# A change to a kernel

A Trainium2 kernel in raw Bass. Each change is traced through the code before it is run; then its result is given, and at the end why.

## The inputs

The reference program's inputs, by name, type and shape:

~~~text
x: float32 [2, 1024, 256]
ctx_1024: float32 [2, 154, 256]
fside_Bx16xSxS2_0: float32 [2, 16, 1024, 154]
mask_Bx16xSxS2_bk1: bool [2, 16, 1024, 154]
L0_attn_W_to: float32 [128, 256]
L0_attn_log_decay: float32 [64]
L0_attn_frequencies: float32 [64]
L0_attn_W_from: float32 [256, 128]
L0_attn_ln1_g: float32 [256]
L0_attn_ln1_b: float32 [256]
L0_attn_ln3_g: float32 [256]
L0_attn_ln3_b: float32 [256]
L0_attn_W_ffn1: float32 [1024, 256]
L0_attn_b_ffn1: float32 [1024]
L0_attn_W_ffn2: float32 [256, 1024]
L0_attn_b_ffn2: float32 [256]
L0_xattn_Wq: float32 [256, 256]
L0_xattn_bq: float32 [256]
L0_xattn_Wk: float32 [256, 256]
L0_xattn_bk: float32 [256]
L0_xattn_Wv: float32 [256, 256]
L0_xattn_bv: float32 [256]
L0_xattn_Wo: float32 [256, 256]
L0_xattn_bo: float32 [256]
L0_ffn_w1: float32 [1024, 256]
L0_ffn_conv_w: float32 [1024, 1, 3]
L0_ffn_conv_b: float32 [1024]
L0_ffn_w2: float32 [256, 1024]
L1_attn_Q: float32 [64, 256, 16]
L1_attn_K: float32 [64, 256, 16]
L1_attn_V: float32 [64, 256, 16]
L1_attn_W: float32 [256, 64, 16]
L1_xattn_q_weights: float32 [256, 16, 64]
L1_xattn_k_weights: float32 [256, 16, 64]
L1_xattn_v_weights: float32 [256, 16, 64]
L1_xattn_g_weights: float32 [256, 16, 64]
L1_xattn_g_bias: float32 [16, 64]
L1_xattn_o_weights: float32 [16, 64, 256]
L1_xattn_o_bias: float32 [256]
L1_ffn_w_gate: float32 [768, 256]
L1_ffn_w_up: float32 [768, 256]
L1_ffn_w_down: float32 [256, 768]
~~~

## The kernel

This version passes the check below. Parts that the changes do not touch are left out, as marked.

~~~python
from contextlib import ExitStack
import numpy as np
import concourse.bass as bass
from concourse import mybir
F32 = mybir.dt.float32
F32R = mybir.dt.float32r
BF16 = mybir.dt.bfloat16
U8 = mybir.dt.uint8
ALU = mybir.AluOpType
ACT = mybir.ActivationFunctionType
AX = mybir.AxisListType
P = 128
B, S, D = 2, 1024, 256
N = B * S
NT = N // P
BT = S // P
# ... lines 17 to 22 left out
EC = 8
# ... lines 24 to 40 left out
        self.eng, self.sem, self.met = eng, signal, {}
    def wait_ge(self, name, value):
        if value > self.met.get(name, 0):
            self.met[name] = value
            self.eng.wait_ge(self.sem(name), value)
class Order:
    def __init__(self):
        self.steps, self.number, self.count = [], {}, {}
    def add(self, *steps):
        for step in steps:
            kind = step[0]
            self.count[kind] = self.count.get(kind, 0) + 1
            self.number[step] = self.count[kind]
            self.steps.append(step)
    def at(self, *step):
        return self.number[step]
# ... lines 57 to 67 left out
def weave(first, second, lead=0, spare=0, heavy=1, cost=1.0):
    n, m = len(first), len(second)
    spent = lambda j: min(j, heavy) * cost + max(0, j - heavy)
    i = j = 0
    while i < n or j < m:
        if j >= m or (i < n and (i - lead) * spent(m) <= spent(j) * (n - spare - lead)):
            yield first[i]
            i += 1
        else:
            yield second[j]
            j += 1
class Kernel:
    pass
def rows(x, n=P):
    return bass.AP(x.tensor, x.offset, [[0, n], [1, x.shape[-1]]])
def lane_of(L, T):
    return {0: T % LANES, 1: T // BT, 2: T // BT, 3: 2 + T // BT, 4: T % WIDE, 5: T % LANES, 6: 0, 7: T % LANES}[L]
def turn_room(k, L, T):
    if ("turn", L, T) in k.room:
        return k.room["turn", L, T]
    return 7 - lane_of(L, T), "ln.put", k.turn_before.get((L, T), 0)
def net_half(L, T):
    return D if L == 4 else T // BT * D if L in (1, 2, 5) else 0
def norm_chain(L, T):
    if L:
        yield ("r", L, T)
    yield ("stats", L, T)
    yield ("aggr", L, T)
    yield ("unit", L, T)
    if L not in (3, 7):
        yield ("turn", L, T)
        yield ("put", L, T)
    if L == 7:
        yield ("store", T)
def norm_vector(e, w, k):
    sem, at = k.sem, k.order.at
    def src(L, T):
        return k.xt(T) if L == 0 else k.r4[:, lane_of(L, T), :]
    def stats(L, T):
        if L:
            w.wait_ge("ln.r", at("r", L, T))
        e.bn_stats(k.st6[:, lane_of(L, T), :], src(L, T)).then_inc(sem("ln.stats"), 1)
    def aggr(L, T):
        w.wait_ge("ln.stats", at("stats", L, T))
        e.bn_aggr(k.mv[:, lane_of(L, T), :], k.st6[:, lane_of(L, T), :]).then_inc(sem("ln.aggr"), 1)
    def unit(L, T):
        lane = lane_of(L, T)
        w.wait_ge("ln.rstd", at("aggr", L, T))
        if L in (0, 1):
# ... lines 117 to 119 left out
        dst = k.xs4[:, lane, :] if L in (0, 1, 7) else k.xt(T)
        e.tensor_scalar(dst, src(L, T), k.mv[:, lane, 0:1], k.rstd[:, lane, 1:2], ALU.subtract, ALU.mult).then_inc(sem("ln.unit"), 1)
    return {"stats": stats, "aggr": aggr, "unit": unit}
def norm_pool(e, w, k):
    sem, at = k.sem, k.order.at
    def aggr(L, T):
        rs = k.rstd[:, lane_of(L, T), :]
        w.wait_ge("ln.aggr", at("aggr", L, T))
        e.tensor_scalar(rs[:, 0:1], k.mv[:, lane_of(L, T), 1:2], 1e-5, None, ALU.add).then_inc(sem("ln.eps"), 1)
        w.wait_ge("ln.eps", at("aggr", L, T))
        e.tensor_tensor(rs[:, 1:2], rs[:, 0:1], k.neghalf[:, :], ALU.pow).then_inc(sem("ln.rstd"), 1)
    return {"aggr": aggr}
def norm_tensor(e, w, k):
    sem, at = k.sem, k.order.at
    def turn(L, T):
        lane = lane_of(L, T)
        w.wait_ge("ln.unit", at("unit", L, T))
# ... lines 137 to 144 left out
def norm_scalar(e, w, k):
    sem, at = k.sem, k.order.at
    def put(L, T):
        bank, half = turn_room(k, L, T)[0], net_half(L, T)
        w.wait_ge("ln.turn", at("turn", L, BT + T % BT if L in (1, 2) else T))
        if L in (0, 1):
            g = 4 * L
            for c in range(DC):
                m = e.activation(k.XT[:, c, T * P:(T + 1) * P], k.PS[:, bank, half + c * P:half + (c + 1) * P], ACT.Identity,
                                 scale=k.lnc[:, g + c:g + c + 1], bias=k.lnc[:, g + 2 + c:g + 3 + c])
        else:
            m = e.copy(k.XT[:, :, T * P:(T + 1) * P], k.PS[:, bank, half:half + D].rearrange("p (c q) -> p c q", c=DC))
        m.then_inc(sem("ln.put"), 1)
    return {"put": put}
def flips_tensor(e, w, k):
    sem = k.sem
    def flip(n):
        kind, srcs, dst, bank, by = k.flips[n]
# ... lines 163 to 178 left out
        if kind in ("qk", "v"):
            w.wait_ge("load." + kind, 32 if kind == "qk" else 16)
            w.wait_ge("t1.hb", EC * NT // 4)
            w.wait_ge("t1.tap", vector_chunk(NT // 4, 0))
            w.wait_ge("t1.xqT", NT // 2)
# ... lines 184 to 187 left out
        if ("flip", n) in k.room:
            w.wait_ge(*k.room["flip", n][1:])
        else:
            for name in ("scalar", "vector"):
                w.wait_ge("flip." + name, k.flip_free[n][name])
        ps, rows_, width = flip_space(k, n)
        idn = k.identb if kind in ("w1i", "w2i") else k.ident
        for q, x in enumerate(srcs):
            m = e.transpose(ps[0:width, q * rows_:(q + 1) * rows_], x, idn[0:rows_, 0:rows_])
        m.then_inc(sem("flip.turn"), 1)
    return {"flip": flip}
def flip_space(k, n):
    kind, srcs, dst, bank, by = k.flips[n]
    bank = k.room.get(("flip", n), (bank,))[0]
    return k.PS[:, bank, :] if srcs[0].dtype == F32 else k.PS[:, bank, :].bitcast(BF16), srcs[0].shape[0], srcs[0].shape[1]
def flip_source(k, n):
    kind, srcs, dst, bank, by = k.flips[n]
    ps, rows_, width = flip_space(k, n)
    src = ps[0:width, 0:len(srcs) * rows_]
    return dst, src.rearrange("p (h v) -> p h v", v=16) if kind in ("x0q", "x0k") else src
def flips_scalar(e, w, k):
    sem, at = k.sem, k.order.at
    def flip(n):
        if k.flips[n][4] != "scalar":
            return
        dst, src = flip_source(k, n)
        w.wait_ge("flip.turn", at("flip", n))
        if k.flips[n][0] == "x0q":
            e.mul(dst, src, 0.25).then_inc(sem("flip.scalar"), 1)
        else:
            e.copy(dst, src).then_inc(sem("flip.scalar"), 1)
    return {"flip": flip}
def flips_vector(e, w, k):
    sem, at = k.sem, k.order.at
    def flip(n):
        if k.flips[n][4] != "vector":
            return
        dst, src = flip_source(k, n)
        w.wait_ge("flip.turn", at("flip", n))
        e.tensor_copy(dst, src).then_inc(sem("flip.vector"), 1)
    return {"flip": flip}
def opening_tiles(k, sb, sc):
# ... lines 230 to 245 left out
    k.wj = sb("wj", [P, EC * D], scope=sc)
# ... lines 247 to 252 left out
    k.wr = [sb("t1", [P, EC * D], scope=sc), sb("t2", [P, DC * EC * P], scope=sc)]
    k.wi = [sb("t1i", [P, EC * D], BF16, scope=sc), sb("t2i", [P, DC * EC * P], BF16, scope=sc)]
def opening_order(k):
    o = k.order
    k.flip_of("spectral", [k.wt[:, 0:P], k.wt[:, P:D]], k.wtT[:, :, :].rearrange("p c f -> p (c f)"), 6, "vector")
    k.flip_of("spectral", [k.wf[:, c, :] for c in range(2)], k.wfT[:, :], 5, "vector")
    o.add(("open",))
    o.add(("flip", 0), ("flip", 1))
# ... lines 261 to 267 left out
def opening_sync(e, w, k):
    sem, a = k.sem, k.a
    def open_():
# ... lines 271 to 279 left out
        e.dma_start(k.wr[0][:, :].rearrange("p (c d) -> p c d", c=EC), a["L0_ffn_w1"].rearrange("(c p) d -> p c d", p=P)).then_inc(sem("load.ternary"), 16)
# ... lines 281 to 283 left out
def opening_scalar(e, w, k):
    sem, a = k.sem, k.a
    def open_():
        e.dma_start(k.b2r[:, :], rows(a["L0_attn_b_ffn2"])).then_inc(sem("load.spectral"), 16)
        for n, name in enumerate(("ln1_g", "ln1_b", "ln3_g", "ln3_b")):
            e.dma_start(k.lnc[:, 2 * n:2 * n + 2], a["L0_attn_" + name].rearrange("(c p) -> p c", p=P)).then_inc(sem("load.spectral"), 16)
        e.dma_start(k.b1c[:, :], a["L0_attn_b_ffn1"].rearrange("(c p) -> p c", p=P)).then_inc(sem("load.spectral"), 16)
        for b in range(B):
            for n, name in enumerate(("log_decay", "frequencies")):
# ... lines 293 to 296 left out
        for n, name in enumerate(("bq", "bk")):
# ... lines 298 to 311 left out
def opening_vector(e, w, k):
    sem = k.sem
# ... lines 314 to 348 left out
    def coefficients():
# ... lines 350 to 352 left out
        for dst, col in ((first[:, :, :, 0], 8), (first[:, :, :, 3], 8), (second[:, :, :, 0], 12), (second[:, :, :, 3], 7)):
            e.tensor_scalar(dst, dst, k.par[:, col:col + 1], None, ALU.add)
    return {"open": open_, "spectrum": spectrum, "coefficients": coefficients}
def opening_pool(e, w, k):
    sem = k.sem
# ... lines 358 to 376 left out
    sem = k.sem
# ... lines 378 to 385 left out
def recurrence_order(k):
    o = k.order
    for d in range(DC):
        for h in range(2):
            k.flip_of("ffn", [k.w1[:, c, d * P:(d + 1) * P] for c in range(4 * h, 4 * h + 4)], k.W1T[:, d, h * 512:(h + 1) * 512], 3 + h, "scalar")
    for n, j in enumerate(range(0, 8, 2)):
        k.flip_of("ffn", [k.w2[:, c, q * P:(q + 1) * P] for q in (j, j + 1) for c in range(2)],
                  k.W2T[:, j:j + 2, :].rearrange("p q d -> p (q d)"), 1 + n % 2, "scalar")
    first = list(range(2, len(k.flips)))
    for b in range(B):
        k.flip_of("context", [k.cm[:, b, c * P:(c + 1) * P] for c in range(DC)], k.ctxT[:, :, b * S2:b * S2 + P], 6 + b, "scalar")
# ... lines 397 to 436 left out
    for n, T in enumerate(k.near_tiles):
        needs["n.query", T] = [("put", 2, T)] + ([("r", 3, k.near_tiles[n - 2])] if n > 1 else [])
# ... lines 439 to 463 left out
        self.o, self.needs, self.steps = o, needs, iter(steps)
        self.take()
    def take(self):
        self.left, self.step = next(self.steps, (0, None))
    def offer(self, passed):
        while self.step and all(s in self.o.number for s in self.needs.get(self.step, ())):
# ... lines 470 to 477 left out
def network_chain(t):
    pair = [b * BT + t for b in range(B)]
    def norm(L, gap):
        for kind, wait in (("r", gap), ("stats", 0), ("aggr", 0), ("unit", 5), ("turn", 0), ("put", 0)):
# ... lines 482 to 491 left out
def recurrence_vector(e, w, k):
    sem, at = k.sem, k.order.at
    def tern_scale():
        w.wait_ge("aside", 1)
        e.tensor_scalar(k.wsc[:, 2:4], k.PS[:, 0, 0:2], 1.0 / (D * EC * P), 1e-5, ALU.mult, ALU.max).then_inc(sem("tern.factor"), 1)
# ... lines 497 to 517 left out
    def r(L, T):
# ... lines 519 to 521 left out
        else:
            w.wait_ge("net.down", at("down", 1, t))
            w.wait_ge("net.bias", at("down", b, t))
        e.scalar_tensor_tensor(k.r4[:, b, :], k.PS[:, 0, b * D:(b + 1) * D], 0.1, k.xt(T), ALU.mult, ALU.add).then_inc(sem("ln.r"), 1)
    return {"tern_scale": tern_scale, "tern_inverse": tern_inverse, "rec": rec, "carry": carry, "r12": r}
def recurrence_tensor(e, w, k):
    sem, at = k.sem, k.order.at
# ... lines 529 to 537 left out
    def from_(b, t):
        w.wait_ge("rec.out", t + 1)
        if t:
            w.wait_ge("ln.put", at("put", 2, BT + t - 1))
        e.matmul(k.PS[:, 0, b * D:(b + 1) * D], k.zs[:, b, :], k.wfT[:, :], start=True, stop=True).then_inc(sem("net.from"), 1)
    def up(t, j):
        for b in range(B):
            w.wait_ge("ln.put", at("put", 1, b * BT + t))
# ... lines 546 to 556 left out
def recurrence_scalar(e, w, k):
    sem, at = k.sem, k.order.at
# ... lines 559 to 570 left out
    def tern_round():
        w.wait_ge("tern.factor", 2)
        for n in range(2):
            e.activation(k.wr[n][:, :], k.wr[n][:, :], ACT.Identity, scale=k.wsc[:, 4 + n:5 + n], bias=k.magic[:, 0:1]).then_inc(sem("tern.scalar"), 1)
    def tern_int():
        for n in range(2):
            w.wait_ge("tern.clip", n + 1)
            e.activation(k.wi[n][:, :], k.wr[n][:, :], ACT.Identity, bias=k.magic[:, 1:2]).then_inc(sem("tern.scalar"), 1)
    def up(t, j):
# ... lines 580 to 582 left out
        e.activation(k.hT[:, j, :, :].rearrange("p b q -> p (b q)"), k.PS[:, j % 2, 0:B * P], ACT.Gelu, bias=k.b1c[:, j:j + 1]).then_inc(sem("net.gelu"), 1)
# ... lines 584 to 593 left out
def recurrence_pool(e, w, k):
    sem, at = k.sem, k.order.at
# ... lines 596 to 605 left out
    def r(L, T):
        if L == 1:
            w.wait_ge("ln.r", at("r", L, T))
            e.tensor_tensor(k.xt(T), k.xt(T), k.r4[:, T // BT, :], ALU.add).then_inc(sem("net.added"), 1)
    def down(b, t):
        w.wait_ge("net.added", at("down", b, t))
        e.tensor_tensor(k.xt(b * BT + t), k.xt(b * BT + t), k.b2s[:, :], ALU.add).then_inc(sem("net.bias"), 1)
# ... lines 613 to 640 left out
def near_sums(T):
    yield 24, ("n.mix", T)
    yield 8, ("n.spread", T)
# ... lines 644 to 647 left out
    yield 1, ("stats", 3, T)
    yield 1, ("aggr", 3, T)
    yield 5, ("unit", 3, T)
def near_tensor(e, w, k):
    sem, at, PS = k.sem, k.order.at, k.PS
    def key(m):
        w.wait_ge("flip.scalar", k.x0flipped)
# ... lines 655 to 664 left out
    def query(T):
        n = at("n.query", T)
        w.wait_ge("ln.put", at("put", 2, T))
# ... lines 668 to 674 left out
    def score(T, part):
        n, b = at("n.query", T), T // BT
# ... lines 677 to 692 left out
    def turned(T):
        n, b = at("n.query", T), T // BT
# ... lines 695 to 705 left out
    def mix(T):
        n, b = at("n.query", T), T // BT
# ... lines 708 to 717 left out
    def spread(T):
# ... lines 719 to 722 left out
        y.then_inc(sem("n.spread"), 1)
# ... lines 724 to 735 left out
    return {"n.key": key, "n.value": value, "n.query": query, "n.score": score, "n.peak": peak, "n.turned": turned, "n.mix": mix, "n.spread": spread, "n.back": back, "n.out": out}
def near_scalar(e, w, k):
    sem, at, PS = k.sem, k.order.at, k.PS
    def key(m):
        w.wait_ge("n.key", m + 1)
        w.wait_ge("x0.ones", 1)
        e.activation(k.nkT[:, m, :, 0:S2], PS[:, m, 0:B * S2].rearrange("p (b s) -> p b s", b=B), ACT.Identity, bias=k.x0col[:, 4 + m:5 + m]).then_inc(sem("n.k"), 1)
    def queries(n):
        for m in range(4):
            y = e.activation(k.nqT[:, n % 2, m, :], PS[:, 2 + n % 2, m * P:(m + 1) * P], ACT.Identity, bias=k.x0qs[:, m:m + 1])
# ... lines 746 to 764 left out
    def mix(T):
        n = at("n.query", T)
        w.wait_ge("n.mix", n)
        w.wait_ge("n.spread", n - 1)
# ... lines 769 to 775 left out
def near_vector(e, w, k):
    sem, at, PS = k.sem, k.order.at, k.PS
# ... lines 778 to 786 left out
    def top(T, part):
# ... lines 788 to 790 left out
        for j in range(4):
            if part:
                dst, src = k.nnm[:, 3, j, 0:1], PS[:, 4 + j, 0:S2]
            else:
                dst, src = k.nnm[:, 0:3, j, 0], PS[:, 4 + j, 0:3 * S2].rearrange("p (m s) -> p m s", m=3)
            e.tensor_reduce(dst, src, AX.X, ALU.max, negate=True).then_inc(sem("n.max"), 1)
    def normal(T):
        n = at("n.query", T)
        own = PS[:, 2 + n % 2, :].rearrange("p (h v) -> p h v", v=32)
        w.wait_ge("n.spread", n)
# ... lines 801 to 810 left out
def near_pool(e, w, k):
    sem, at = k.sem, k.order.at
    def out(T):
        w.wait_ge("ln.put", at("put", 2, T))
        e.tensor_tensor(k.xt(T), k.xt(T), k.x0bo[:, :], ALU.add).then_inc(sem("n.offset"), 1)
    return {"n.out": out}
def ternary_tiles(k, sb, sc):
    k.hb = sb("hb", [P, B, EC, S + 2], scope=sc)
    k.cw = sb("cw", [P, EC, 4], scope=sc)
    k.s1 = sb("s1", [P, 2, 4, 4], scope=sc)
    k.s2 = sb("s2", [P, 2, 4, 4], scope=sc)
    k.tqT = sb("tqT", [P, 2, DC, 512], scope=sc)
    k.cv = sb("cv", [P, RING, 512], scope=sc)
    k.cd = sb("cd", [P, 2, 3, P], scope=sc)
    k.hs = sb("hs", [P, 2, 512, EC], scope=sc)
    k.mxt = sb("mxt", [P, 512], scope=sc)
    k.dg = sb("dg", [P, 4, P], scope=sc)
    k.rsb = sb("rsb", [P, 512], scope=sc)
    k.hm_ = sb("hm_", [P, WIDE, P, EC], scope=sc)
    k.hq = sb("hq", [P, WIDE, P, EC], BF16, scope=sc)
RING = 9
def by_tensor(j):
    return j % 4 == 3
def vector_chunk(u, j):
    return EC * 3 // 4 * u + j - j // 4
def vector_silu(n):
    u, r = divmod(n, EC * 3 // 4)
    return EC * u + r + r // 3 + 1
# ... lines 839 to 890 stand in the diff
def ternary_vector(e, w, k):
    sem, at, PS = k.sem, k.order.at, k.PS
    def small(name, u, s, src, weight):
        e.tensor_reduce(s[:, 0, :], src, AX.X, ALU.max, apply_absolute_value=True).then_inc(sem(name), 1)
        w.wait_ge(name, 5 * u + 1)
        e.tensor_scalar(s[:, 0, :], s[:, 0, :], 1e-5, None, ALU.max).then_inc(sem(name), 1)
        w.wait_ge(name, 5 * u + 2)
        e.reciprocal(s[:, 1, :], s[:, 0, :]).then_inc(sem(name), 1)
        e.tensor_scalar(s[:, 3, :], s[:, 0, :], weight, 1.0 / 127.0, ALU.mult, ALU.mult).then_inc(sem(name), 1)
        w.wait_ge(name, 5 * u + 3)
        e.tensor_scalar(s[:, 2, :], s[:, 1, :], 127.0, None, ALU.mult).then_inc(sem(name), 1)
    def steps1(u):
        small("t1.small", u, k.s1[:, u % 2, :, :], k.X[:, 4 * u * D:4 * (u + 1) * D].rearrange("p (t d) -> p t d", t=4), k.wsc[:, 2:3])
    def round1(T):
        w.wait_ge("t1.scale", T + 1)
        e.tensor_scalar(k.xs4[:, T % 4, :], k.xs4[:, T % 4, :], MAGIC, k.s1[:, T // 4 % 2, 3, T % 4:T % 4 + 1], ALU.subtract, ALU.mult).then_inc(sem("t1.round"), 1)
    def diagonals():
        w.wait_ge("load.ternary", 64)
        for q in range(2):
            for n in range(3):
                y = e.tensor_scalar(k.cd[:, q, n, :], k.ident[:, :], k.cw[:, 4 * q + 3, n:n + 1], None, ALU.mult)
        y.then_inc(sem("t2.diagonals"), 1)
    def conv(u, j):
        if by_tensor(j):
            return
        n = vector_chunk(u, j)
        y = k.cv[:, n % RING, :]
        w.wait_ge("zero", 3)
        w.wait_ge("t1.tap", n + 1)
        e.scalar_tensor_tensor(y, tap(k, u, j, 0), k.cw[:, j, 0:1], y, ALU.mult, ALU.add).then_inc(sem("t2.taps"), 1)
        w.wait_ge("t2.taps", 2 * n + 1)
        if u % 2 == 0:
            w.wait_ge("t1.hb", EC * (u + 1) + j + 1)
        e.scalar_tensor_tensor(y, tap(k, u, j, 2), k.cw[:, j, 2:3], y, ALU.mult, ALU.add).then_inc(sem("t2.taps"), 1)
    def most(u):
        w.wait_ge("t2.silu", EC * (u + 1))
        w.wait_ge("t2.across", u)
        e.tensor_reduce(k.mxt[:, :], k.hs[:, u % 2, :, :], AX.X, ALU.max, apply_absolute_value=True).then_inc(sem("t2.max"), 1)
    def steps2(u):
        w.wait_ge("t2.across", u + 1)
        small("t2.small", u, k.s2[:, u % 2, :, :], PS[:, 3, :].rearrange("p (t q) -> p t q", t=4), k.wsc[:, 3:4])
    def diag(u):
        w.wait_ge("t2.small", 5 * (u + 1))
        w.wait_ge("t2.spread", u)
        inverse = bass.AP(k.s2, (u % 2 * 4 + 2) * 4, [[32, P], [1, 4], [0, P]])
        e.tensor_tensor(k.dg[:, :, :], bass.AP(k.ident, 0, [[P, P], [0, 4], [1, P]]), inverse, ALU.mult).then_inc(sem("t2.diag"), 1)
    def scale2(T):
        u, q = T // 4, T % 4
        w.wait_ge("t2.rsb", u + 1)
        w.wait_ge("t2.round", T - 1)
        e.tensor_tensor(k.hm_[:, T % 2, :, :], k.hs[:, u % 2, q * P:(q + 1) * P, :], bass.AP(k.rsb, q * P, [[512, P], [1, P], [0, EC]]), ALU.mult).then_inc(sem("t2.scale"), 1)
    def round2(T):
        w.wait_ge("t2.scale", T + 1)
        w.wait_ge("t2.mm", T - 1)
        e.tensor_scalar(k.hq[:, T % 2, :, :], k.hm_[:, T % 2, :, :], MAGIC, MAGIC, ALU.add, ALU.subtract).then_inc(sem("t2.round"), 1)
    def r(L, T):
        w.wait_ge("t2.mm", T + 1)
        e.scalar_tensor_tensor(k.r4[:, T % 2, :], PS[:, 4 + T % 2, 0:D], k.s2[:, T // 4 % 2, 3, T % 4:T % 4 + 1], k.xt(T), ALU.mult, ALU.add).then_inc(sem("ln.r"), 1)
    return {"t1.steps": steps1, "t1.round": round1, "t2.diagonals": diagonals, "t2.conv": conv, "t2.max": most, "t2.steps": steps2, "t2.diag": diag, "t2.scale": scale2, "t2.round": round2, "r4": r}
def tap(k, u, j, n):
    return k.hb[:, u // 2, j, u % 2 * 512 + n:u % 2 * 512 + n + 512]
def ternary_tensor(e, w, k):
    sem, at, PS = k.sem, k.order.at, k.PS
    def turn1(u, hf):
        w.wait_ge("t1.round", 4 * u + 2 * hf + 2)
        w.wait_ge("t1.xqT", at("t1.turn", u, hf) - 1)
        for c in range(DC):
            for q in range(2):
                m = e.transpose(PS[:, 2, (2 * c + q) * P:(2 * c + q + 1) * P], k.xs4[:, 2 * hf + q, c * P:(c + 1) * P], k.ident[:, :])
        m.then_inc(sem("t1.turn"), 1)
    def mm1(u, j):
        n = EC * u + j + 1
        w.wait_ge("t1.xqT", 2 * u + 2)
        if n > 2:
            w.wait_ge("t1.hb", n - 2)
            before = divmod(n - 3, EC)
            if not by_tensor(before[1]):
                w.wait_ge("t1.tap", vector_chunk(*before) + 1)
        for c in range(DC):
            m = e.matmul(PS[:, n % 2, :], k.w1f[:, c, j * P:(j + 1) * P], k.tqT[:, u % 2, c, :], start=c == 0, stop=c == DC - 1)
        m.then_inc(sem("t1.mm"), 1)
    def conv(u, j):
        if not by_tensor(j):
            return
        w.wait_ge("zero", 3)
        w.wait_ge("t2.diagonals", 1)
        w.wait_ge("t1.hb", EC * (u + (u + 1) % 2) + j + 1)
        w.wait_ge("t2.silu", EC * (u - 1) + j + 1)
        for n in range(3):
            m = e.matmul(PS[:, 6 + j // 4, :], k.cd[:, j // 4, n, :], tap(k, u, j, n), start=n == 0, stop=n == 2)
        m.then_inc(sem("t2.conv"), 1)
    def across(u):
        w.wait_ge("t2.max", u + 1)
        w.wait_ge("t2.rsb", u)
        for q in range(4):
            m = e.transpose(PS[:, 3, q * P:(q + 1) * P], k.mxt[:, q * P:(q + 1) * P], k.ident[:, :])
        m.then_inc(sem("t2.across"), 1)
    def spread(u):
        w.wait_ge("t2.diag", u + 1)
        e.matmul(PS[:, 3, :], k.ones[:, :], k.dg[:, :, :].rearrange("p t q -> p (t q)"), start=True, stop=True).then_inc(sem("t2.spread"), 1)
    def mm2(T):
        w.wait_ge("t2.round", T + 1)
        if T >= 2:
            w.wait_ge("ln.put", at("put", 4, T - 2))
        for j in range(EC):
            m = e.matmul(PS[:, 4 + T % 2, 0:D], k.hq[:, T % 2, :, j], k.w2i[:, j, :], start=j == 0, stop=j == EC - 1)
        m.then_inc(sem("t2.mm"), 1)
    return {"t1.turn": turn1, "t1.mm": mm1, "t2.conv": conv, "t2.across": across, "t2.spread": spread, "t2.mm": mm2}
def ternary_scalar(e, w, k):
    sem, at, a, PS = k.sem, k.order.at, k.a, k.PS
    def taps():
        e.dma_start(k.cw[:, :, 0:3], a["L0_ffn_conv_w"].rearrange("(c p) o t -> p c (o t)", p=P)).then_inc(sem("load.ternary"), 16)
        e.dma_start(k.cw[:, :, 3], a["L0_ffn_conv_b"].rearrange("(c p) -> p c", p=P)).then_inc(sem("load.ternary"), 16)
    def scale1(T):
        u = T // 4
        w.wait_ge("t1.small", 5 * (u + 1))
        if u:
            w.wait_ge("t1.turn", at("t1.turn", u - 1, T % 4 // 2))
        e.activation(k.xs4[:, T % 4, :], k.xt(T), ACT.Identity, scale=k.s1[:, u % 2, 2, T % 4:T % 4 + 1], bias=k.magic[:, 0:1]).then_inc(sem("t1.scale"), 1)
    def turn1(u, hf):
        w.wait_ge("t1.turn", at("t1.turn", u, hf))
        if u >= 2:
            w.wait_ge("t1.mm", EC * (u - 1))
        e.copy(k.tqT[:, u % 2, :, hf * 256:(hf + 1) * 256], PS[:, 2, :].rearrange("p (c q) -> p c q", c=DC)).then_inc(sem("t1.xqT"), 1)
    def mm1(u, j):
        n = EC * u + j + 1
        w.wait_ge("load.ternary", 64)
        w.wait_ge("t1.mm", n)
        e.copy(tap(k, u, j, 1), PS[:, n % 2, :]).then_inc(sem("t1.hb"), 1)
        if by_tensor(j):
            return
        v = vector_chunk(u, j)
# ... lines 1023 to 1029 stand in the diff
        if by_tensor(j):
            w.wait_ge("t2.conv", 2 * u + j // 4 + 1)
            e.activation(dst, PS[:, 6 + j // 4, :], ACT.Silu, bias=k.cw[:, j, 3:4]).then_inc(sem("t2.silu"), 1)
        else:
            v = vector_chunk(u, j)
            w.wait_ge("t2.taps", 2 * v + 2)
            e.activation(dst, k.cv[:, v % RING, :], ACT.Silu).then_inc(sem("t2.silu"), 1)
    def spread(u):
# ... lines 1038 to 1044 stand in the diff
        e.memset(k.hb[:, :, :, 0:S + 2:S + 1], 0.0).then_inc(sem("zero"), 1)
    return {"taps": taps}
def causal_tiles(k, sb, sc, inner):
    k.YT = sb("YT", [P, HP, S], scope=sc)
    k.WzT = sb("WzT", [P, HP, D], scope=sc)
    k.fsrc = sb("fsrc", [P, 3 * IC * D], scope=sc)
    k.fraw = {n: k.fsrc[:, i * IC * D:(i + 1) * IC * D] for i, n in enumerate(("gate", "up", "down"))}
    k.fam = sb("fam", [P, 3, IC * D // 32], scope=sc)
    k.fs = sb("fs", [P, 3, IC * D // 32], scope=sc)
    k.wqkv = [sb(f"w{n}T", [P, DC, H * 64], scope=inner) for n in "qkv"]
    for n, (kind, srcs, dst, bank, by) in enumerate(k.flips):
        if kind in ("qk", "v"):
            k.flips[n] = (kind, srcs, k.wqkv[dst[0]][:, dst[1], dst[2] * 512:(dst[2] + 1) * 512], bank, by)
    k.wz = k.YT[:, 6:8, :]
    k.wzp = [t[:, :, :].rearrange("p n d -> p (n d)") for t in (k.r4, k.xs4)]
    k.qT = [sb(f"qT{s}", [P, S], scope=inner) for s in range(2)]
    k.kT = [sb(f"kT{s}", [P, S], scope=inner) for s in range(2)]
    k.V = [sb(f"V{s}", [P, BT, P], scope=inner) for s in range(2)]
    k.px = [sb(f"px{s}", [P, 2, S], scope=inner) for s in range(2)]
    k.pT = [sb(f"pT{s}", [P, 2 * BT, P], scope=inner) for s in range(2)]
# ... lines 1065 to 1068 left out
def causal_order(k):
    o = k.order
    n0 = len(k.flips)
    for n, p in enumerate(range(0, HP, 2)):
        k.flip_of("wz", [k.wzp[c][:, q * P:(q + 1) * P] for q in (p, p + 1) for c in range(DC)],
                  k.WzT[:, p:p + 2, :].rearrange("p q d -> p (q d)"), 4 + n % 2, ("vector", "scalar")[n % 2])
    wz = [[("wzp",)]] + [[("flip", n)] for n in range(n0, len(k.flips))]
    o.add(("causal_load", 2), ("causal_setup",))
    def prepare(u):
        return [[("cq", u, 0)], [("ck", u, 0)], [("cv", u, 0)], [("cq", u, 1)], [("ck", u, 1)], [("cv", u, 1)]]
    def tail(b):
        groups = []
        for T in range(b * BT, (b + 1) * BT):
            chain = list(norm_chain(5, T))
            groups.append([("zout", T), *chain[:3]])
            groups.append(chain[3:])
        return groups
    units = [(u, qt) for u in range(2 * HP) for qt in range(BT)]
    for group in prepare(0):
        o.add(*group)
    for n, (u, qt) in enumerate(units):
        if qt == 0:
            rest = prepare(u + 1) if u + 1 < len(units) // BT else []
# ... lines 1092 to 1099 left out
        for _ in range(min(total, 1 - (1 - total) * qt // (BT - 1)) - (total - len(rest))):
            o.add(*rest.pop(0))
# ... lines 1102 to 1106 left out
    k.turned = {by: sum(k.flips[x[1]][4] == by for x in o.steps if x[0] == "flip") for by in ("scalar", "vector")}
    k.piece, causal, free, made = {}, [], [("c.q", 0)] * 3, [0, 0]
    for step in o.steps:
        ends = []
        if step[0] in ("cq", "ck", "cv"):
            ends = [(step, "c." + step[0][1], o.at(*step))]
        elif step[0] == "zout" and step[1] < BT:
            ends = [(step, "ln.r", o.at("r", 5, step[1]))]
        elif step[0] == "flip" and k.flips[step[1]][0] == "wz":
            by = k.flips[step[1]][4]
            ends = [(step, "flip." + by, sum(k.flips[x[1]][4] == by for x in o.steps if x[0] == "flip" and x[1] <= step[1]))]
        elif step[0] == "turn" and step[1] == 5 and step[2] < BT:
            ends = [(step, "ln.put", o.at("put", *step[1:]))]
        elif step[0] == "ct":
            for i in range(len(causal_groups(step[2]))):
# ... lines 1122 to 1124 left out
                ends.append((step + (i,), ("c.pT.vector", "c.pT.scalar")[by], made[by]))
        for key, name, value in ends:
            n = len(causal) % 3
            causal.append(key)
            k.room[key] = ((4, 5, 7)[n], *free[n])
            free[n] = (name, value)
def tail_order(k):
# ... lines 1132 to 1134 left out
    for n, nm in enumerate(k.fraw):
        extra += [[("f.weight", n, i)] for i in range(4)]
        n0 = len(k.flips)
        if nm == "down":
            u = k.fraw[nm].rearrange("p (c d) -> p c d", c=DC)
            for i, m in enumerate(range(0, IC, 2)):
                k.flip_of(nm, [u[:, c, q * P:(q + 1) * P] for q in (m, m + 1) for c in range(DC)],
                          k.wdT[:, m:m + 2, :].rearrange("p m d -> p (m d)"), 2 + i % 2, "scalar")
        else:
            u = k.fraw[nm].rearrange("p (c d) -> p c d", c=IC)
            for i, (d, m) in enumerate((d, m) for d in range(DC) for m in range(2)):
                k.flip_of(nm, [u[:, c, d * P:(d + 1) * P] for c in range(3 * m, 3 * m + 3)], k.wT[nm][:, d, m * 384:(m + 1) * 384], 2 + i % 2, "scalar")
        extra += [[("flip", i)] for i in range(n0, len(k.flips))]
    extra, late = extra[:12], extra[12:]
    for m in range(HP):
        extra.append([("x.key", m)] + ([("x.value", m // 4, (0, 512)[m // 2 % 2])] if m % 2 else []))
# ... lines 1151 to 1153 left out
    chains = [[[("zout", T)], [("r", 5, T), ("stats", 5, T), ("aggr", 5, T)], [("unit", 5, T), ("turn", 5, T), ("put", 5, T)]] for T in range(BT, NT)]
    rounds = len(chains) + 2
    for n in range(rounds):
        o.add(*[step for i, chain in enumerate(chains) if 0 <= n - i < 3 for step in chain[n - i]])
        for _ in range(len(extra) * (n + 1) // rounds - len(extra) * n // rounds):
            o.add(*extra[_ + len(extra) * n // rounds])
    for T in range(BT, NT):
        k.room["turn", 5, T] = (T % 2, "ln.r", o.at("r", 5, T))
# ... lines 1162 to 1164 left out
def causal_groups(qt):
    blocks = [(h, j) for h in (1, 0) for j in range(qt + 1)]
    return [blocks[i:i + 4] for i in range(0, len(blocks), 4)]
def causal_tensor(e, w, k):
    sem, at, PS = k.sem, k.order.at, k.PS
    def cq(u, blk):
        b, pair = u // HP, u % HP
        bank, name, value = k.room["cq", u, blk]
# ... lines 1173 to 1176 left out
    def ck(u, blk):
        b, pair = u // HP, u % HP
        bank, name, value = k.room["ck", u, blk]
# ... lines 1180 to 1183 left out
    def cv(u, hf):
        b, pair = u // HP, u % HP
        bank, name, value = k.room["cv", u, hf]
        w.wait_ge(name, value)
        for q in range(4):
            t0 = b * S + (hf * 4 + q) * P
# ... lines 1190 to 1211 left out
    def ct(u, qt):
        ring = (at("cs", u, qt) - 1) % 2
        w.wait_ge("c.normal1", at("cn", u, qt))
        for i, group in enumerate(causal_groups(qt)):
            bank, name, value = k.room["ct", u, qt, i]
            w.wait_ge(name, value)
            for q, (h, j) in enumerate(group):
# ... lines 1219 to 1235 left out
    def zout(T):
        t, bank = T % BT, T % 2
        w.wait_ge("c.y", 2 * (T // BT + 1) * HP)
        for by in ("scalar", "vector"):
            w.wait_ge("flip." + by, k.turned[by])
        if T < BT:
            bank, name, value = k.room["zout", T]
            w.wait_ge(name, value)
        elif t >= 2:
            w.wait_ge("ln.put", at("put", 5, T - 2))
# ... lines 1246 to 1249 left out
def causal_scalar(e, w, k):
    sem, at, PS = k.sem, k.order.at, k.PS
    def cq(u, blk):
        w.wait_ge("c.qmm", at("cq", u, blk))
        e.mul(k.qT[u % 2][:, blk * 512:(blk + 1) * 512], PS[:, k.room["cq", u, blk][0], :], 1.0 / 256).then_inc(sem("c.q"), 1)
    def cs(u, qt):
        n = at("cs", u, qt) - 1
        width = (qt + 1) * P
        for h in range(2):
# ... lines 1259 to 1261 left out
            if n >= 2:
                pu, pqt = divmod(n - 2, BT)
                w.wait_ge("c.turn", k.piece["ct", pu, pqt, len(causal_groups(pqt)) - 1][2])
            e.activation(k.px[n % 2][:, h, 0:width], src, ACT.Exp, bias=k.cnm[:, n % 4, h:h + 1], accum_out=k.cl[:, n % 4, h:h + 1]).then_inc(sem("c.exp"), 1)
    def ct(u, qt):
        ring = (at("cs", u, qt) - 1) % 2
        for i, group in enumerate(causal_groups(qt)):
            by, _, n = k.piece["ct", u, qt, i]
            if by == "scalar":
                w.wait_ge("c.turn", n)
                e.copy(k.pT[ring][:, 4 * i:4 * i + len(group), :].rearrange("p b q -> p (b q)"), PS[:, k.room["ct", u, qt, i][0], 0:len(group) * P]).then_inc(sem("c.pT.scalar"), 1)
# ... lines 1273 to 1277 left out
def causal_vector(e, w, k):
    sem, at, PS = k.sem, k.order.at, k.PS
# ... lines 1280 to 1283 left out
    def ck(u, blk):
        w.wait_ge("c.kmm", at("ck", u, blk))
        e.tensor_copy(k.kT[u % 2][:, blk * 512:(blk + 1) * 512], PS[:, k.room["ck", u, blk][0], :]).then_inc(sem("c.k"), 1)
    def cv(u, hf):
        w.wait_ge("c.vmm", at("cv", u, hf))
        e.tensor_copy(k.V[u % 2][:, hf * 4:hf * 4 + 4, :].rearrange("p j v -> p (j v)"), PS[:, k.room["cv", u, hf][0], :]).then_inc(sem("c.v"), 1)
# ... lines 1290 to 1298 left out
    def ct(u, qt):
        ring = (at("cs", u, qt) - 1) % 2
        for i, group in enumerate(causal_groups(qt)):
            by, _, n = k.piece["ct", u, qt, i]
            if by == "vector":
                w.wait_ge("c.turn", n)
                e.tensor_copy(k.pT[ring][:, 4 * i:4 * i + len(group), :].rearrange("p b q -> p (b q)"), PS[:, k.room["ct", u, qt, i][0], 0:len(group) * P]).then_inc(sem("c.pT.vector"), 1)
# ... lines 1306 to 1314 left out
    def r(L, T):
        ln = T % LANES
        w.wait_ge("c.zout", at("zout", T))
        e.scalar_tensor_tensor(k.r4[:, ln, :], PS[:, k.room["zout", T][0] if T < BT else T % 2, 0:D], 1.0 / 16, k.xt(T), ALU.mult, ALU.add).then_inc(sem("ln.r"), 1)
    return {"wzp": wzp, "ck": ck, "cv": cv, "cs": cs, "ct": ct, "cn": cn, "r5": r}
def causal_pool(e, w, k):
    sem, at = k.sem, k.order.at
# ... lines 1322 to 1331 left out
def causal_sync(e, w, k):
    sem, a = k.sem, k.a
    def load(part):
        if part < 2:
            w.wait_ge("t2.silu", EC * 2 * (part + 1))
            for n in ((0, 1), (2,))[part]:
                e.dma_start(k.raw[n], a["L1_attn_" + "QKV"[n]].rearrange("q d h -> q (d h)")).then_inc(sem(("load.qk", "load.v")[part]), 16)
# ... lines 1339 to 1343 left out
    return {"causal_load": load}
# ... lines 1345 to 1393 left out
            o.add(("turn", 6, g - 2), ("put", 6, g - 2), ("f.tile", g - 2))
# ... lines 1395 to 1400 left out
    T = NT - 1
    o.add(("stats", 6, T), ("aggr", 6, T), ("unit", 6, T), ("turn", 6, T), ("put", 6, T), ("f.tile", T))
# ... lines 1403 to 1405 left out
    for step in k.order.steps:
# ... lines 1407 to 1417 left out
def cross_tensor(e, w, k):
    sem, at, PS = k.sem, k.order.at, k.PS
# ... lines 1420 to 1439 left out
    def query(g, hf):
# ... lines 1441 to 1445 left out
        project("q", g, hf, bank).then_inc(sem("x.query"), 1)
# ... lines 1447 to 1464 left out
    def gate(g, hf):
        bank, name, value = k.xroom["x.gate", g, hf]
        w.wait_ge(name, value)
        project("g", g, hf, bank).then_inc(sem("x.gate"), 1)
# ... lines 1469 to 1481 left out
    def out(g):
        w.wait_ge("x.y", at("x.mix", g, 1))
        if g:
            w.wait_ge("ln.r", at("r", 6, g - 1))
            w.wait_ge("ln.put", at("put", 6, g - 1))
# ... lines 1487 to 1490 left out
def cross_scalar(e, w, k):
    sem, at, PS = k.sem, k.order.at, k.PS
# ... lines 1493 to 1498 left out
    def query(g, hf):
        w.wait_ge("x.query", at("x.query", g, hf))
        e.mul(k.xqT[:, 4 * hf:4 * hf + 4, :].rearrange("p m q -> p (m q)"), PS[:, k.xroom["x.query", g, hf][0], :], 0.125).then_inc(sem("x.qT"), 1)
# ... lines 1502 to 1513 left out
    def gate(g, hf):
        bank = k.xroom["x.gate", g, hf][0]
        w.wait_ge("x.gate", at("x.gate", g, hf))
        if g:
            w.wait_ge("x.y", at("x.mix", g - 1, hf))
# ... lines 1519 to 1523 left out
def cross_vector(e, w, k):
    sem, at, PS = k.sem, k.order.at, k.PS
# ... lines 1526 to 1560 left out
    def mix(g, hf):
        w.wait_ge("x.mix", at("x.mix", g, hf))
        w.wait_ge("x.gT", at("x.gate", g, hf))
        blocks = slice(4 * hf, 4 * hf + 4)
        e.scalar_tensor_tensor(k.xyT[:, blocks, :].rearrange("p m q -> p (m q)"), k.xgT[:, blocks, :].rearrange("p m q -> p (m q)"), 1.0,
                               PS[:, k.xroom["x.mix", g, hf][0], :], ALU.add, ALU.mult).then_inc(sem("x.y"), 1)
# ... lines 1567 to 1572 left out
    sem, at = k.sem, k.order.at
# ... lines 1574 to 1592 left out
    sem, a, at = k.sem, k.a, k.order.at
# ... lines 1594 to 1616 left out
def swiglu_order(k):
# ... lines 1618 to 1638 left out
    ahead = 3
# ... lines 1640 to 1652 left out
def swiglu_sync(e, w, k):
    sem, a, at = k.sem, k.a, k.order.at
    def store(T):
        w.wait_ge("ln.unit", at("unit", 7, T))
# ... lines 1657 to 1662 left out
def swiglu_vector(e, w, k):
    sem, at, PS = k.sem, k.order.at, k.PS
# ... lines 1665 to 1687 left out
    def tile(T):
        w.wait_ge("ln.unit", at("unit", 6, T))
# ... lines 1690 to 1745 left out
    def round_(T):
        w.wait_ge("f.scaled", N // 512 + T + 1)
        w.wait_ge("f.down", T - LANES + 1)
        e.tensor_scalar(k.oq[:, T % LANES, :, :], k.G[:, :, T * P:(T + 1) * P], MAGIC, None, ALU.subtract).then_inc(sem("f.round"), 1)
# ... lines 1750 to 1754 left out
def swiglu_tensor(e, w, k):
    sem, at, PS = k.sem, k.order.at, k.PS
# ... lines 1757 to 1763 left out
    def mm(h, v, m):
# ... lines 1765 to 1769 left out
        x.then_inc(sem("f.mm"), 1)
    def down(T):
        ln = T % LANES
        w.wait_ge("f.round", T + 1)
# ... lines 1774 to 1779 left out
def swiglu_scalar(e, w, k):
    sem, at, PS = k.sem, k.order.at, k.PS
    s = lambda n: k.stp[:, n:n + 1]
    up, down = k.magic[:, 0:1], k.magic[:, 1:2]
    def input_(i):
        x = k.XT[:, :, i * 512:(i + 1) * 512]
        w.wait_ge("f.step", SCALES[0])
        e.activation(x, x, ACT.Identity, scale=s(5), bias=up).then_inc(sem("f.scaled"), 1)
    def mm(h, v, m):
        n, i, m = at("f.mm", h, v, m), v // 2, v % 2 * HALF + m
        w.wait_ge("f.mm", n)
        e.copy((k.G, k.U)[h][:, m, i * 512:(i + 1) * 512], PS[:, (n - 1) % 4, :]).then_inc(sem("f.copy"), 1)
    def even(v):
        g = part(k.G, v)
        w.wait_ge("f.step", SCALES[1])
        e.activation(g, g, ACT.Identity, scale=s(6), bias=up).then_inc(sem("f.gq"), 1)
        w.wait_ge("f.gq", 2 * v + 1)
        e.activation(g, g, ACT.Identity, bias=down).then_inc(sem("f.gq"), 1)
        w.wait_ge("f.gq", 2 * v + 2)
        w.wait_ge("f.value", 2 * (v - 2))
        e.activation(k.sg[:, v % 3, :, :], g, ACT.Sigmoid, scale=s(1)).then_inc(sem("f.sigmoid"), 1)
    def up_(v):
        u = part(k.U, v)
        w.wait_ge("f.step", SCALES[2])
        e.activation(u, u, ACT.Identity, scale=s(7), bias=up).then_inc(sem("f.tu"), 1)
    def times(v):
        g = part(k.G, v)
        w.wait_ge("f.step", SCALES[3])
        e.activation(g, g, ACT.Identity, scale=s(8), bias=up).then_inc(sem("f.t3"), 1)
    def round_(T):
        g = k.G[:, :, T * P:(T + 1) * P]
        w.wait_ge("f.step", SCALES[4])
        e.activation(g, g, ACT.Identity, scale=s(9), bias=up).then_inc(sem("f.scaled"), 1)
    return {"f.in": input_, "f.mm": mm, "f.even": even, "f.up": up_, "f.times": times, "f.round": round_}
def walk(e, w, k, steps):
    for step in k.order.steps:
# ... lines 1816 to 1848 left out
        k.a, k.out, k.sem, k.order = a, out, Signals(nc, ctx), Order()
        k.flips = []
        def sb(name, shape, dt=F32, scope=None):
            return (scope or ctx).enter_context(nc.sbuf_tensor(name, shape, dt))
        k.PS = ctx.enter_context(nc.psum_tensor("PS", [P, 8, 512], F32))
# ... lines 1854 to 1867 left out
        k.flip_of = lambda *entry: k.flips.append(entry)
# ... lines 1869 to 1872 left out
        k.room = {}
# ... lines 1874 to 1902 left out
        for step in k.order.steps:
# ... lines 1904 to 1908 left out
        for step in k.order.steps:
# ... lines 1910 to 1940 left out
~~~

## The check

Each version is built for the chip and then run in the instruction-level simulator with its race detector on. The run must end, and the outputs must be finite and agree with the reference within bounds. A version can fail by a data race, a semaphore race, a deadlock, NaN or inf, wrong values, a read of memory that it has not written, or a refusal by the build. The simulator fills memory that was never written with NaN and refuses most reads of bytes that still belong to an earlier tile.

## Change 1, to the kernel above

~~~diff
--- before.py
+++ after.py
@@ -839,52 +839,53 @@
 def ternary_order(k):
     o = k.order
     blocks = NT // 4
-    def quantise(u):
-        return [[("t1.steps", u)]] + [[("t1.scale", T), ("t1.round", T)] for T in range(4 * u, 4 * u + 4)] + [[("t1.turn", u, 0), ("t1.turn", u, 1)]]
-    def finish(u):
-        tiles = range(4 * u, 4 * u + 4)
-        groups = [[], [("t2.max", u)], [("t2.across", u)], [("t2.steps", u), ("t2.diag", u), ("t2.spread", u)]]
-        parts = [[[("t2.scale", T)], [("t2.round", T), ("t2.mm", T)], [("r", 4, T), ("stats", 4, T), ("aggr", 4, T)], [("unit", 4, T), ("turn", 4, T), ("put", 4, T)]] for T in tiles]
-        for n in range(len(tiles) + 3):
-            groups.append([step for i in range(len(tiles)) if 0 <= n - i < 4 for step in parts[i][n - i]])
-        return groups
-    o.add(("taps",), ("t2.diagonals",))
-    for group in quantise(0):
-        o.add(*group)
-    ahead, behind = [], []
-    for p in range(blocks + 2):
-        if p + 1 < blocks:
-            ahead = quantise(p + 1)
-        if 0 <= p - 2 < blocks:
-            behind = [a + b for a, b in zip(behind + [[]] * len(finish(p - 2)), finish(p - 2))]
-        if p == 3:
-            o.add(("causal_load", 0))
-        for j in range(EC):
-            if p < blocks:
-                o.add(("t1.mm", p, j))
-            n = EC * (p - 1) + j - 1
-            if 0 <= n < EC * blocks:
-                o.add(("t2.conv", n // EC, n % EC))
-            if j > 1 and ahead:
-                o.add(*ahead.pop(0))
-            if behind:
-                o.add(*behind.pop(0))
-    n0, n = len(k.flips), 0
+    slots = {}
+    def put(n, *steps):
+        slots.setdefault(n, []).extend(steps)
     k.raw = [x[0:64, :] for x in (k.hb[:, 0, :, :].rearrange("p j s -> p (j s)")[:, 0:D * H], k.hb[:, 0, :, :].rearrange("p j s -> p (j s)")[:, D * H:2 * D * H],
                                   k.hb[:, 1, :, :].rearrange("p j s -> p (j s)")[:, 0:D * H])]
+    n0 = len(k.flips)
     for m in range(3):
         v = k.raw[m].rearrange("q (d h) -> q h d", h=H)
         for c in range(DC):
             for hf in range(2):
-                k.flip_of(("qk", "qk", "v")[m], [v[:, hf * 8 + q, c * P:(c + 1) * P] for q in range(8)], (m, c, hf), n % 3, ("vector", "scalar")[n % 2])
-                n += 1
-    flips = [("flip", i) for i in range(n0, len(k.flips))]
-    o.add(("causal_load", 1))
-    for group in behind:
-        o.add(*group)
-        o.add(*flips[:2])
-        flips = flips[2:]
-    o.add(*flips)
+                k.flip_of(("qk", "qk", "v")[m], [v[:, hf * 8 + q, c * P:(c + 1) * P] for q in range(8)], (m, c, hf), len(k.flips) % 3, "scalar")
+    o.add(("taps",), ("t1.steps", 0))
+    o.add(*[("t1.scale", T) for T in range(4)], *[("t1.round", T) for T in range(4)], ("t1.turn", 0, 0), ("t1.turn", 0, 1), ("t2.diagonals",))
+    for u in range(blocks):
+        for j in range(EC):
+            put(EC * (u + 1) + j + 2, ("t2.silu", u, j))
+    for u in range(blocks):
+        for j in range(EC):
+            put(EC * u + j, ("t1.mm", u, j))
+            put(EC * (u + 1) + j + 1, ("t2.conv", u, j))
+    for u in range(blocks):
+        n = EC * (u + 2) + 2
+        put(n, ("t2.max", u))
+        put(n + 1, ("t2.across", u))
+        put(n + 2, ("t2.steps", u), ("t2.diag", u))
+        put(n + 3, ("t2.spread", u))
+        for i, T in enumerate(range(4 * u, 4 * u + 4)):
+            put(n + 4 + i, ("t2.scale", T), ("t2.round", T))
+            put(n + 5 + i, ("t2.mm", T))
+            put(n + 6 + i, ("r", 4, T), ("stats", 4, T), ("aggr", 4, T))
+            put(n + 7 + i, ("unit", 4, T))
+            put(n + 8 + i, ("turn", 4, T), ("put", 4, T))
+    for u in range(1, blocks):
+        n = EC * (u - 1)
+        put(n, ("t1.steps", u))
+        for i, T in enumerate(range(4 * u, 4 * u + 4)):
+            put(n + 1 + i, ("t1.scale", T))
+            put(n + 2 + i, ("t1.round", T))
+        put(n + 4, ("t1.turn", u, 0))
+        put(n + 6, ("t1.turn", u, 1))
+    n = EC * (blocks + 1) + 2
+    put(EC * 3 + 2, ("causal_load", 0))
+    put(n, ("causal_load", 1))
+    for i in range(12):
+        put(n + (i // 2 if i < 8 else i - 3), ("flip", n0 + i))
+    for n in sorted(slots):
+        o.add(*slots[n])
     o.meet()
     for T in range(NT):
         k.room["turn", 4, T] = (4 + T % 2, "ln.r", o.at("r", 4, T))
@@ -1023,7 +1024,7 @@
         if v >= RING:
             w.wait_ge("t2.silu", vector_silu(v - RING))
         e.activation(k.cv[:, v % RING, :], PS[:, n % 2, :], ACT.Identity, scale=k.cw[:, j, 1:2], bias=k.cw[:, j, 3:4]).then_inc(sem("t1.tap"), 1)
-    def conv(u, j):
+    def silu(u, j):
         dst = k.hs[:, u % 2, :, j]
         if u >= 2:
             w.wait_ge("t2.scale", 4 * (u - 1))
@@ -1038,7 +1039,7 @@
         w.wait_ge("t2.spread", u + 1)
         w.wait_ge("t2.scale", 4 * u)
         e.copy(k.rsb[:, :], PS[:, 3, :]).then_inc(sem("t2.rsb"), 1)
-    return {"taps": taps, "t1.scale": scale1, "t1.turn": turn1, "t1.mm": mm1, "t2.conv": conv, "t2.spread": spread}
+    return {"taps": taps, "t1.scale": scale1, "t1.turn": turn1, "t1.mm": mm1, "t2.silu": silu, "t2.spread": spread}
 def ternary_pool(e, w, k):
     sem = k.sem
     def taps():
~~~

### Trace

1. The diff, in order.
 - `ternary_order` is rewritten. The group lists `quantise`, `finish`, `ahead` and `behind` go, and a dictionary `slots` emitted by `for n in sorted(slots)` replaces them. This moves every `t1.*`, `t2.*` and `("r"/"stats"/"aggr"/"unit"/"turn"/"put", 4, T)` step, and so touches PS banks 0 to 7, `cv`, `hs`, `hq` and `xs4`.
 - The `qk`/`v` flips change: the bank is `len(k.flips) % 3` and all evacuations are on `"scalar"`.
 - `causal_load` 0 and 1 move to slots 26 and 42.
 - `ternary_scalar.conv` is renamed `silu`, and the returned dictionary maps `"t2.silu"` to it instead of `"t2.conv"`.

2. Constants: `N = 2048`, `NT = 16`, `blocks = 4`, `EC = 8`. Within a slot, steps keep the order of the `put` calls: all silus first, then conv and mm1, then finishes, then quantise. For example, slot 10 holds `silu(0,0)`, `conv(0,1)`, `mm1(1,2)`, then `t1.round` 8 and `t1.scale` 9.

3. Does the `cv` ring stall the scalar queue? The tap of `mm1(1,4)` has v = 6 + 4 - 1 = 9 and waits for `t2.silu` at `vector_silu(0)` = 1. That is `silu(0,0)` in slot 10, and the tap is in slot 12. v = 12 is `mm1(2,0)` in slot 16; `vector_silu(3)` = 5 is `silu(0,4)` in slot 14. v = 15 is `mm1(2,4)` in slot 20; `vector_silu(6)` = 9 is `silu(1,0)` in slot 18. Every producer comes earlier on the scalar queue, so the ring closes.

4. Do conv and silu have their inputs? `conv(0,0)` is in slot 9 and waits `t1.hb` >= 9, raised by `mm1(1,0)` in slot 8. `conv(2,7)` is in slot 32 and waits 8 * 3 + 8 = 32, raised by `mm1(3,7)` in slot 31. `silu(u,j)` waits either `t2.taps` 2v + 2 or `t2.conv` 2u + j//4 + 1, one slot after the conv. For banks 6 and 7, the tensor conv waits `t2.silu` at `EC * (u - 1) + j + 1`, which is `silu(u-1,j)` exactly. These close.

5. Is `hs` reused too soon? `silu(2,0)` in slot 26 waits `t2.scale` >= 4. For block 0 the base is n = 18, so `t2.scale` 0 to 3 are in slots 22 to 25. They need `t2.rsb` 1 from the scalar `spread(0)` in slot 21. No cycle appears there.

6. Quantise for u = 1: steps in slot 0, scales in 1 to 4, rounds in 2 to 5, turns in 4 and 6. `turn1(1,0)` waits `t1.round` >= 6, which the rounds in slots 2 and 3 give. `turn1(1,1)` waits 8, given by slot 5. `mm1(1,0)` in slot 8 waits `t1.xqT` >= 4, given by slot 6. For u = 2 the `tqT` copy in slot 12 waits `t1.mm` >= 8, given by slot 7. This closes.

7. The second half of a block, on the tensor queue. Block 0 has n = 18. The placements are `put(n + 5 + i, ("t2.mm", T))` and `put(n + 8 + i, ("turn", 4, T), ("put", 4, T))`.
 - mm2(0) slot 23, mm2(1) slot 24, mm2(2) slot 25, mm2(3) slot 26.
 - turn(4,0) slot 26, turn(4,1) slot 27, turn(4,2) slot 28, turn(4,3) slot 29.
 So mm2(2) in slot 25 is emitted before turn(4,0) in slot 26.

8. What does mm2(2) wait for? The code is `if T >= 2: w.wait_ge("ln.put", at("put", 4, T - 2))`, so it waits for the count that `put(4,0)` reaches. `norm_scalar.put` first waits `w.wait_ge("ln.turn", at("turn", L, ...))` with T = 0, and `ln.turn` for that step comes from `turn(4,0)` on the tensor engine. That transpose is behind mm2(2) on the same queue. The cycle is: mm2(2) waits put(4,0), put(4,0) waits turn(4,0), turn(4,0) is behind mm2(2).

9. Could the wait be skipped or met otherwise? `wait_ge` skips a value not above `met`, but a value as high as `put(4,0)` could be in `met` only if the tensor stream had already waited for that or a later put. The puts of L = 4 appear first in this phase, and earlier tensor waits such as `at("put", 2, T)` name smaller counts. No other put is added between. The count `at` returns is exactly the position of put(4,0), so earlier puts total one short. The Trainium skill's architecture page says each engine has its own instruction stream and program counter, so the tensor stream does not pass a blocked wait to reach turn(4,0). The LDWEIGHTS pull-ahead of the TensorE page reorders weight loads only; matmuls keep program order.

10. Did the removed code order this differently? There, `parts[i]` had mm in group i + 1 and turn/put in group i + 3. In group 3, index i = 0 (turn 0, put 0) is emitted before i = 2 (round 2, mm 2). So turn(4,0) came before mm2(2), and the same wait was satisfiable. The new layout puts the turn one slot past the mm of T + 2 instead.

11. Extent of the fault. T = 3 in slot 26 waits put(4,1) in slot 27, the same pattern. T = 4 is in slot 31, with put(4,2) in slot 28, which is fine. T = 6 is in slot 33, with put(4,4) in slot 34, cyclic again. It holds in every block. The bodies of `o.meet()` and `walk` are not printed in full. `walk` iterates `k.order.steps`, and `add` fixes the numbers before `meet()` is called.

12. The remaining hunks, briefly. `causal_load` 0 waits `t2.silu` >= 16 on sync only. The flips use banks 0 to 2 with the `t1.hb`, `t1.tap` and `t1.xqT` waits in place. The last silu is in slot 41, before `causal_load` 1 in slot 42. The `silu` rename matches its dictionary key and its steps. Nothing here fails earlier.

13. Weighing: one fault stands, certain on every schedule, in block 0 at T = 2. Tensor is expected to stop at mm2(2), scalar to stop behind it in `put(4,0)`, and the others to run out of progress. The accesses checked before that point are ordered. The forecast is a deadlock.

Verdict before the run: it deadlocks (chance of passing: 3 in 100).

### Result

The version deadlocked.

~~~text
DeadlockException: Deadlock detected!
simulate(): machine quiescent with 50 timeline(s) still parked — deadlock:
  core 0 I-10694: parked on SemWait { wait: SyncWait { sync_type: semaphore, id: 147, ant_name: Some("t1_mm"), wait_mode: sem_ge_imm, wait_value: Some(27), wait_reg: None }, receive_overhead_ns: 8 }
  core 0 I-17943: parked on SemWait { wait: SyncWait { sync_type: semaphore, id: 158, ant_name: Some("t2_mm"), wait_mode: sem_ge_imm, wait_value: Some(3), wait_reg: None }, receive_overhead_ns: 7 }
[cut]
~~~

## Trying a fix

Step 8 found it: t2_mm >= 3 is r(4,2) on vector, lacking mm2(2); t1_mm >= 27 is scalar's mm1(3,2), in slot 26 behind it. The message is cut. turn(4,T) must precede mm2(T+2); one slot earlier does that for all blocks, keeping the matmul placement.

~~~diff
--- before.py
+++ after.py
@@ -871,5 +871,5 @@
             put(n + 6 + i, ("r", 4, T), ("stats", 4, T), ("aggr", 4, T))
             put(n + 7 + i, ("unit", 4, T))
-            put(n + 8 + i, ("turn", 4, T), ("put", 4, T))
+            put(n + 7 + i, ("turn", 4, T), ("put", 4, T))
     for u in range(1, blocks):
         n = EC * (u - 1)
~~~

Slot n + 7 + i now takes unit, turn and put of T in that order, and mm2(T+2) is appended to it by a later i, so every printed wait names an earlier step. Bank 4 + T % 2 stays guarded by ln.r and ln.put. The remaining risk is the flips from slot 42 on: wqkv may share bytes with tiles block 3 still uses, and the allocation and the flip_free counts are left out. Chance of passing: 77 in 100.

The patched version passed the check.

The pass confirms that the moved line cures the deadlock: `mm2(T+2)` keeps its wait, and the transpose behind that put is now emitted first. It also shows no fault in the flips, whose risk in the forecast was a guess at left-out allocation. The forecast's account of slot n + 7 + i holds for i = 0 and 1 only: for i = 2 and 3 in blocks 0 to 2, `mm2(T+2)` belongs to the next block and lies four slots after the turn, and in block 3 there is none. The patched version was not run on a chip. Given up is the slot between `unit` and `turn`. The "must" holds only while `mm2` waits for `put(4, T - 2)`, but that wait also keeps the matmul out of the bank that the put reads, so it cannot simply be dropped.

## Why change 1 failed

A step on an in-order stream may wait only for counts that need nothing emitted later on that stream. The code sets the rule through the `ln.put` wait in `mm2`. That wait protects a bank shared by the `mm2` output and the turn (`4 + T % 2`, half `D`); before the change, the group order of `finish` made it satisfiable.

A chip would hang too (not run): the Trainium skill's hang guide names unsatisfiable semaphore waits as a cause.

The trace in hindsight. The forecast was right. Steps 7 and 8 decided it. Step 13 is false in "scalar to stop behind it in `put(4,0)`": slot 26 emits `mm1(3,2)` before that put, and its copy waits for a matmul that is itself behind `mm2(2)`, so scalar does not reach the put. Step 9 leans partly on left-out earlier orders, and step 11 notes bodies of `meet` and `walk` not fully printed; the parked wait of `r(4,2)` settles that `mm2(2)` did not complete. The inversion that step 11 finds for T = 3 and T = 6 is removed in the patched version by the same moved line.

To carry over. When a hand-placed slot schedule replaces a grouped one, compare, for each wait of a step on an in-order engine, its slot with the slot of every same-engine step that the awaited increment depends on, for every T at which the wait applies; here only the third and fourth T of each block were inverted. Where two slots are equal, compare the order in which the steps are appended.
